# A change to a kernel

A Trainium2 kernel in raw Bass. Each change is traced through the code before it is run; then its result is given, and at the end why.

## The inputs

The reference program's inputs, by name, type and shape:

~~~text
x: float32 [4, 256, 256]
fside_BxSxS_0: float32 [4, 256, 256]
cond_512: float32 [4, 64]
L0_cond_w: float32 [256]
L0_cond_u: float32 [256]
L0_ffn_router: float32 [256, 8]
L0_ffn_w_up_gate: float32 [8, 256, 352]
L0_ffn_w_down: float32 [8, 176, 256]
L0_ffn_shared_w_up_gate: float32 [256, 1408]
L0_ffn_shared_w_down: float32 [704, 256]
L1_cond_w: float32 [256]
L1_cond_u: float32 [256]
L1_ffn_W_up: float32 [256, 256]
L1_ffn_W_down: float32 [256, 256]
L1_ffn_W_gate: float32 [8, 256]
L1_ffn_W_expert: float32 [256, 256]
~~~

## The kernel

This version passes the check below. Parts that the changes do not touch are left out, as marked.

~~~python
from contextlib import ExitStack
import concourse.bass as bass
from concourse import mybir
F32 = mybir.dt.float32
BF16 = mybir.dt.bfloat16
U32 = mybir.dt.uint32
ALU = mybir.AluOpType
ACT = mybir.ActivationFunctionType
AX = mybir.AxisListType
P = 128
B, T, C = 4, 256, 256
CH = C // P
NT = B * T // P
TB = T // P
E, CAP = 8, 320
I, J = 176, 704
IA = 112
IB = I - IA
JC = J // P
JR = J - JC * P
SLOTS = E * CAP
EXP30 = 10686474581524.463
ROUNDS = ((0, 2), (2, 3), (3, 4))
NCHUNK = JC + 1
SPLIT = 4
TURN_AT = {1: 6, 2: 11, 3: 16}
ROUTE_AT = (7, 11, 16)
RANK_AT = (8, 12, 17)
STEPS0_PER_CHUNK = 1
LN1_AT = 11
def adaln_ffn(nc, x_cm, x_tm, k_cm, cond, wu, router, sup, sdn, mup, mdn, l1w, l1e, out):
    slots_in = nc.dram_tensor("slots_in", (SLOTS, C), F32).ap()
    slots_out = nc.dram_tensor("slots_out", (SLOTS, C), F32).ap()
    with ExitStack() as ctx:
        def sb(name, shape, dt=F32):
            return ctx.enter_context(nc.sbuf_tensor(name, shape, dt))
        def sem(name):
            return ctx.enter_context(nc.semaphore(name))
        def sems(name, n):
            return [sem(f"{name}{i}") for i in range(n)]
        k = sb("k", [P, B, CH, T])
        xc = sb("xc", [P, B, CH, T])
        xt = sb("xt", [P, NT, C])
        ek = sb("ek", [P, B, CH, T])
        ekv = sb("ekv", [P, B, CH, T])
        euk = sb("euk", [P, 2, B, CH, T])
# ... lines 47 to 70 left out
        before = sb("before", [P, P], BF16)
        ones = sb("ones", [P, P], BF16)
        iota_e = sb("iota_e", [P, E])
        zero = sb("zero", [P, 512])
        gate_a = sb("gate_a", [P, 2, CAP])
        hid = sb("hid", [P, 2, NCHUNK, T])
        buf = sb("buf", [P, 2, 5, C])
        bufT = sb("bufT", [P, 2, CH, 2 * CAP])
        hidm = sb("hidm", [IA, 2, 2, CAP])
        outb = sb("outb", [P, 2, 3, C])
        got = ek[:].rearrange("p b c t -> p (b c t)").rearrange("p (k n d) -> p k n d", k=2, n=TB * 2)
        got2 = ekv[:].rearrange("p b c t -> p (b c t)").rearrange("p (k n d) -> p k n d", k=2, n=TB * 2)
        lg = sb("lg", [P, NT, E])
        lgm = sb("lgm", [P, NT, E])
        eq = sb("eq", [P, NT, E])
        cand = sb("cand", [P, 2, NT, E])
        oh = sb("oh", [P, 2, NT, E])
        hot = sb("hot", [P, NT, E], BF16)
        ohp = sb("ohp", [P, 2, NT, E])
        top = sb("top", [P, 2, NT])
        first = sb("first", [P, 2, NT])
        eidx = sb("eidx", [P, 2, NT])
        pos = sb("pos", [P, 2, NT])
        posc = sb("posc", [P, 2, NT])
        over = sb("over", [P, 2, NT])
        slot = sb("slot", [P, 2, NT])
        valid = sb("valid", [P, 2, NT])
        put_at = sb("put_at", [P, 2, NT], U32)
        get_at = sb("get_at", [P, 2, NT], U32)
        dtop = sb("dtop", [P, NT])
        dth = sb("dth", [P, NT])
        cw = sb("cw", [P, 2, NT])
        h1 = sb("h1", [P, 2, CH, T])
        hid1 = sb("hid1", [P, 2, CH, T])
# ... lines 105 to 108 left out
        def bank(name):
            return ctx.enter_context(nc.psum_tensor(name, [P, 512], F32))
# ... lines 111 to 121 left out
        for kind, _, j in chunks:
# ... lines 123 to 127 left out
        for l, b in exp_order:
            n_exp += CH + (l == 0) + ((l, b) == (0, 0))
            exp_count[l, b] = n_exp
        EXP0 = [exp_count[0, b] for b in range(B)]
        EXP1 = [exp_count[1, b] for b in range(B)]
        def chunk_before(c):
            need = 0
            for b_ in chunk_banks[c]:
                last = max((i for i in range(c) if b_ in chunk_banks[i]), default=-1)
                need = max(need, last + 1)
            return need
        ld_k, ld_x = sems("ld_k", B), sems("ld_x", B)
        ld_small, ld_cond, ld_router = sem("ld_small"), sem("ld_cond"), sem("ld_router")
        ld_sup, ld_sdn, ld_xt = sems("ld_sup", 3), sem("ld_sdn"), sem("ld_xt")
        ld_mup, ld_mdn = sems("ld_mup", 4), sem("ld_mdn")
        ld_l1 = sem("ld_l1")
        consts = sem("consts")
        zeroed = sem("zeroed")
        prep = sem("prep")
        exp_done = sem("exp_done")
        tanh_done = sem("tanh_done")
        vec = sem("vec")
        h0_ready = sem("h0_ready")
        htp_ready = sem("htp_ready")
        htok_ready = sem("htok_ready")
        lg_ready = sem("lg_ready")
        den_ready = sem("den_ready")
        ln_done = sem("ln_done")
        rec_ready = sem("rec_ready")
        hot_ready = sem("hot_ready")
        pos_ready = sem("pos_ready")
        dtop_ready = sem("dtop_ready")
        dth_ready = sem("dth_ready")
        put_ready = sem("put_ready")
        routed = sem("routed")
        up_ready = sem("up_ready")
# ... lines 164 to 189 left out
        def got_of(b, j, i):
            g = got if b < 2 else got2
            return g[:, j, (b % 2) * TB + i]
        def store_expert(sp, e):
            sp.wait_ge(mo_taken, 2 * (e + 1))
            rows = slots_out[e * CAP:(e + 1) * CAP]
            sp.dma_start(rows[0:2 * P].rearrange("(r p) d -> p r d", p=P), outb[:, e % 2, 0:2]).then_inc(written[e % 2], 16)
            sp.dma_start(rows[2 * P:CAP], outb[0:CAP - 2 * P, e % 2, 2]).then_inc(written[e % 2], 16)
        def ranks(pe, mm, r):
            b0, b1 = ROUNDS[r]
            n0, n1 = b0 * TB, b1 * TB
            pe.wait_ge(hot_ready, r + 1)
            dst = tp[1][:, 64 + n0 * E:64 + n1 * E]
            last = mm(dst, before[:], hot[:, n0:n1], True, n1 == 1)
            for n in range(n1 - 1):
                lo = max(n + 1, n0)
                last = mm(tp[1][:, 64 + lo * E:64 + n1 * E], ones[:], hot[:, n:n + 1].to_broadcast([P, n1 - lo, E]), False, n == n1 - 2)
            last.then_inc(pos_ready, 1)
        @block.sync
        def _(sp):
            sp.dma_start(wu_s[:], wu).then_inc(ld_small, 16)
            sp.dma_start(k[:, 0], k_cm[:, 0]).then_inc(ld_k[0], 16)
            sp.dma_start(cond_s[:], cond.unsqueeze(0).to_broadcast([P, B, 64])).then_inc(ld_cond, 16)
            sp.dma_start(xc[:, 0], x_cm[:, 0]).then_inc(ld_x[0], 16)
            sp.dma_start(turn[:, 0, P:], router[:, 0]).then_inc(ld_router, 16)
# ... lines 215 to 235 left out
            sp.dma_start(l1e_s[:], l1e).then_inc(ld_l1, 16)
            sp.wait_ge(scattered, 16 * 2 * NT)
            for q in range(E // 2):
                if q >= 2:
# ... lines 240 to 246 left out
            for n in range(NT):
                sp.wait_ge(y_done, n + 1)
                sp.dma_start(out[n * P:(n + 1) * P], xt[:, n]).then_inc(stored, 16)
            sp.wait_ge(stored, 16 * NT)
        @block.gpsimd
        def _(pool):
            nc.gpsimd.memset(zero[:], 0.0).then_inc(consts, 1)
            nc.gpsimd.memset(ident[:], 0.0).then_inc(consts, 1)
            nc.gpsimd.memset(ones[:], 1.0).then_inc(consts, 1)
            for e in range(E):
                nc.gpsimd.memset(iota_e[:, e:e + 1], float(e)).then_inc(consts, 1)
            pool.wait_ge(consts, 3 + E)
            nc.gpsimd.affine_select(out=ident[:], in_=ident[:], compare_op=ALU.not_equal, fill=1.0, base=0,
                                    pattern=[[-1, P]], channel_multiplier=1).then_inc(consts, 1)
            for c in range(CH):
                eye = turn[:, c, c * E:c * E + P]
                nc.gpsimd.affine_select(out=eye, in_=zero[:, 0:P], compare_op=ALU.not_equal, fill=1.0, base=0,
                                        pattern=[[-1, P]], channel_multiplier=1).then_inc(consts, 1)
            nc.gpsimd.affine_select(out=before[:], in_=ones[:], compare_op=ALU.is_ge, fill=0.0, base=-1,
                                    pattern=[[1, P]], channel_multiplier=-1).then_inc(consts, 1)
            def cap(a):
                nc.gpsimd.tensor_scalar(a, a, EXP30, 0.0, ALU.min, ALU.max).then_inc(prep, 1)
            for b in range(B):
                pool.wait_ge(exp_done, EXP0[b])
                cap(ek[:, b])
                cap(euk[:, 0, b])
                pool.wait_ge(prep, 4 * b + 1)
                nc.gpsimd.tensor_tensor(ekv[:, b], ek[:, b], k[:, b], ALU.mult).then_inc(prep, 1)
                pool.wait_ge(prep, 4 * b + 2)
                if b >= 2:
                    pool.wait_ge(h0_ready, b - 1)
                nc.gpsimd.tensor_tensor(euv[:, b % 2], euk[:, 0, b], k[:, b], ALU.mult).then_inc(prep, 1)
            for b in range(B):
                pool.wait_ge(exp_done, EXP1[b])
                cap(euk[:, 1, b])
                pool.wait_ge(prep, 4 * B + 2 * b + 1)
                nc.gpsimd.tensor_tensor(k[:, b], euk[:, 1, b], k[:, b], ALU.mult).then_inc(prep, 1)
            pool.wait_ge(zeroed, 160)
            for r, (b0, b1) in enumerate(ROUNDS):
                pool.wait_ge(put_ready, r + 1)
                pool.wait_ge(htok_ready, b1 * TB)
                for n in range(b0 * TB, b1 * TB):
                    for j in range(2):
                        nc.gpsimd.indirect_dma_start(
                            out=slots_in, out_offset=bass.IndirectOffsetOnAxis(ap=put_at[:, j, n:n + 1], axis=0),
                            in_=htok[:, n], in_offset=None, bounds_check=SLOTS - 1, oob_is_err=False).then_inc(scattered, 16)
            pool.wait_ge(written[0], 32 * (E // 2))
            pool.wait_ge(written[1], 32 * (E // 2))
            pool.wait_ge(q1_ready, B)
            pool.wait_ge(routed, len(ROUNDS))
            for b in range(B):
                for i in range(TB):
                    for j in range(2):
                        nc.gpsimd.indirect_dma_start(
                            out=got_of(b, j, i), out_offset=None, in_=slots_out,
                            in_offset=bass.IndirectOffsetOnAxis(ap=get_at[:, j, b * TB + i:b * TB + i + 1], axis=0)).then_inc(gathered[b], 16)
        @block.scalar
        def _(act):
            act.wait_ge(ld_small, 16)
            nc.scalar.activation(ew[:, 0], wu_s[:, 0:2], ACT.Exp).then_inc(exp_done, 1)
            act.wait_ge(exp_done, 1)
            nc.scalar.activation(ew[:, 1], ew[:, 0], ACT.Exp, scale=-1.0).then_inc(exp_done, 1)
            def exps(l, b):
                if l == 0:
                    act.wait_ge(ld_k[b], 16)
                    nc.scalar.activation(ek[:, b], k[:, b], ACT.Exp).then_inc(exp_done, 1)
                for c in range(CH):
                    nc.scalar.activation(euk[:, l, b, c], k[:, b, c], ACT.Exp, bias=wu_s[:, 2 + l, c:c + 1]).then_inc(exp_done, 1)
                if (l, b) == (0, 0):
                    act.wait_ge(vec, 1)
                    nc.scalar.activation(gate_t[:, 0], zsum[:], ACT.Exp, scale=-1.0).then_inc(exp_done, 1)
            def guess0():
                act.wait_ge(den_ready, 1)
                nc.scalar.activation(rden[:], df[:], ACT.Ln).then_inc(ln_done, 1)
                act.wait_ge(ln_done, 1)
                nc.scalar.activation(rden[:], rden[:], ACT.Exp, scale=-1.0).then_inc(rec_ready, 1)
            def guess1():
                act.wait_ge(den_ready, 2 * B)
                nc.scalar.activation(euk[:, 1], ek[:], ACT.Ln).then_inc(ln_done, 1)
                act.wait_ge(ln_done, 2)
                nc.scalar.activation(euk[:, 1], euk[:, 1], ACT.Exp, scale=-1.0).then_inc(rec_ready, 1)
            def tanh_x(b):
                act.wait_ge(ld_x[b], 16)
                nc.scalar.activation(xc[:, b], xc[:, b], ACT.Tanh, scale=0.5).then_inc(tanh_done, 1)
# ... lines 331 to 337 left out
            def turned(b):
                act.wait_ge(htp_ready, b + 1)
                for i in range(TB):
                    rows = tp[i][:, 0:2 * (P + E)].rearrange("p (c d) -> p c d", d=P + E)[:, :, 0:P]
                    nc.scalar.copy(htok[:, b * TB + i].rearrange("p (c d) -> p c d", d=P), rows).then_inc(htok_ready, 1)
                for i in range(TB):
                    nc.scalar.copy(lg[:, b * TB + i], tp[i][:, P:P + E]).then_inc(lg_ready, 1)
            def silu(c):
                act.wait_ge(up_ready, c + 1)
# ... lines 347 to 357 left out
                else:
                    src, dst = bank0[P - IB:P, 0:CAP], gate_a[0:IB, c % 2]
                nc.scalar.activation(dst, src, ACT.Silu).then_inc(silu_ready, 1)
            def take_bufT(q):
                for i in range(3):
                    act.wait_ge(btp_ready, 3 * q + i + 1)
                    n = min(2, 5 - 2 * i)
                    dst = bufT[:, q % 2, :, 2 * i * P:(2 * i + n) * P]
                    src = tp[(3 * q + i) % 2][:, 0:n * CH * P].rearrange("p (c s) -> p c s", c=CH)
                    nc.scalar.copy(dst, src).then_inc(bufT_ready, 1)
            def take_out(e):
                if e >= 2:
                    act.wait_ge(written[e % 2], 32 * (e // 2))
                act.wait_ge(mo_ready, 2 * e + 1)
                nc.scalar.copy(outb[:, e % 2, 0:2], dn[0][:].rearrange("p (r d) -> p r d", r=2)).then_inc(mo_taken, 1)
                act.wait_ge(mo_ready, 2 * e + 2)
                nc.scalar.copy(outb[0:CAP - 2 * P, e % 2, 2], dn[1][0:CAP - 2 * P, 0:C]).then_inc(mo_taken, 1)
            turned(0)
            for c in range(nearly):
# ... lines 377 to 380 left out
                for r, (b0, b1) in enumerate(ROUNDS):
                    if c == ROUTE_AT[r]:
                        act.wait_ge(dtop_ready, r + 1)
                        nc.scalar.activation(dth[:, b0 * TB:b1 * TB], dtop[:, b0 * TB:b1 * TB], ACT.Tanh, scale=0.5).then_inc(dth_ready, 1)
            take_bufT(0)
            for e in range(E):
# ... lines 387 to 397 left out
            def tanh_x1(b):
                act.wait_ge(x1T_ready, b + 1)
                if b >= 2:
                    act.wait_ge(ex_ready, b - 1)
                nc.scalar.activation(h1[:, b % 2], tp[b % 2][:].rearrange("p (c t) -> p c t", c=CH), ACT.Tanh, scale=0.5).then_inc(tanh1_done, 1)
# ... lines 403 to 413 left out
        def _(v):
            ticks = [0]
            def tick(ins):
                ticks[0] += 1
                ins.then_inc(vec, 1)
                return ticks[0]
            def after(n):
                v.wait_ge(vec, n)
            v.wait_ge(ld_cond, 16)
            tick(nc.vector.reduce_sum(zsum[:], cond_s[:], AX.X))
            tick(nc.vector.memset(nb[:, :, T:T + 1], 0.0))
            tick(nc.vector.memset(db[:, :, T:T + 1], 0.0))
            v.wait_ge(exp_done, exp_count[0, 0])
            after(tick(nc.vector.tensor_scalar(gate_t[:, 1], gate_t[:, 0], 1.0, None, ALU.add)))
            after(tick(nc.vector.reciprocal(gate_t[:, 2], gate_t[:, 1])))
# ... lines 429 to 431 left out
            for l in range(2):
                for b in range(B):
                    n = tick(nc.vector.tensor_scalar(decay[:, l, b], ew[:, 1, l], halfp[:, b:b + 1], None, ALU.mult))
            after(n)
            def scans(src, fwd, bwd, dec, b):
                for c in range(CH):
                    d = dec[c].to_broadcast([P, T])
                    tick(nc.vector.tensor_tensor_scan(fwd[:, c], d, src[:, b, c], 0.0, ALU.mult, ALU.add))
                    n = tick(nc.vector.tensor_tensor_scan(rev(bwd[:, c, 0:T]), d, rev(src[:, b, c]), 0.0, ALU.mult, ALU.add))
                after(n)
            def both_ways(fwd, bwd, dec):
                for c in range(CH):
                    n = tick(nc.vector.scalar_tensor_tensor(out=fwd[:, c], in0=bwd[:, c, 1:T + 1], scalar=dec[c],
                                                            in1=fwd[:, c], op0=ALU.mult, op1=ALU.add))
                after(n)
            def newton(den, r0):
                after(tick(nc.vector.tensor_tensor(den, den, r0, ALU.mult)))
                after(tick(nc.vector.scalar_tensor_tensor(out=den, in0=den, scalar=-2.0, in1=r0, op0=ALU.add, op1=ALU.mult)))
            def wkv(l, b, step):
                eu = euk[:, l, b]
                dec = [decay[:, l, b, c:c + 1] for c in range(CH)]
                den, num = (df[:], nf[:]) if l == 0 else (ek[:, b], ekv[:, b])
                pooled = 4 * b if l == 0 else 4 * B + 2 * b
                if step == 0:
                    if l == 0:
                        v.wait_ge(prep, pooled + 1)
                    scans(ek, df, db, dec, b)
                elif step == 1:
                    both_ways(df, db, dec)
                    v.wait_ge(prep, pooled + (2 if l == 0 else 1))
                    after(tick(nc.vector.tensor_tensor(df[:], eu, df[:], ALU.add)))
                    nc.vector.tensor_scalar(den, df[:], 1e-8, None, ALU.max).then_inc(den_ready, 1)
                elif step == 2:
                    if l == 0:
                        v.wait_ge(prep, pooled + 3)
                    scans(ekv, nf, nb, dec, b)
                    both_ways(nf, nb, dec)
                elif step == 3:
                    v.wait_ge(prep, pooled + (4 if l == 0 else 2))
                    after(tick(nc.vector.tensor_tensor(num, nf[:], euv[:, b % 2] if l == 0 else k[:, b], ALU.add)))
                    if l == 0 and b == 0:
                        v.wait_ge(rec_ready, 1)
                        newton(den, rden[:])
                    elif l == 0:
                        v.wait_ge(den_ready, b + 1)
                        after(tick(nc.vector.reciprocal(den, den)))
                elif l == 0:
                    scale = noscale if b == 0 else oscale
                    after(tick(nc.vector.scalar_tensor_tensor(out=nf[:], in0=nf[:], scalar=scale[:, b:b + 1],
                                                              in1=df[:], op0=ALU.mult, op1=ALU.mult)))
                    v.wait_ge(tanh_done, b + 1)
                    nc.vector.scalar_tensor_tensor(out=xc[:, b], in0=xc[:, b], scalar=1.0, in1=nf[:],
                                                   op0=ALU.add, op1=ALU.mult).then_inc(h0_ready, 1)
                    v.wait_ge(h0_ready, b + 1)
                else:
                    if b == 0:
                        v.wait_ge(rec_ready, 2)
                    newton(den, eu)
                    nc.vector.scalar_tensor_tensor(out=eu, in0=num, scalar=noscale[:, b:b + 1],
                                                   in1=den, op0=ALU.mult, op1=ALU.mult).then_inc(q1_ready, 1)
                    v.wait_ge(q1_ready, b + 1)
            def hidden(c):
                v.wait_ge(silu_ready, c + 1)
                banks = [hb[i] for i in chunk_banks[c]]
                kind, b, j = chunks[c]
                if kind == "shared":
                    if b >= 2:
                        v.wait_ge(sh_ready, b - 1)
                    if j < JC:
                        up, g, dst = banks[0][:, T:2 * T], gate_a[:, c % 2, 0:T], hid[:, b % 2, j]
                    else:
                        up, g, dst = banks[0][0:JR, 0:T], gate_a[0:JR, c % 2, 0:T], hid[0:JR, b % 2, j]
                else:
                    e = b
                    if e >= 2:
                        v.wait_ge(mo_ready, 2 * (e - 1))
                    if j == 0:
                        up, g, dst = banks[1][0:IA, 0:CAP], gate_a[0:IA, c % 2], hidm[:, e % 2, 0]
                    else:
                        up, g, dst = banks[0][0:IB, 0:CAP], gate_a[0:IB, c % 2], hidm[0:IB, e % 2, 1]
                nc.vector.tensor_tensor(dst, up, g, ALU.mult).then_inc(hid_ready, 1)
            def take_shared(b):
                v.wait_ge(sh_ready, b + 1)
                if b == 0:
                    v.wait_ge(ld_xt, 16)
                t = xt[:, b * TB:(b + 1) * TB]
                nc.vector.tensor_tensor(t, dn[b % 2][:].rearrange("p (n d) -> p n d", n=TB), t, ALU.add).then_inc(sh_taken, 1)
            def route(r):
                b0, b1 = ROUNDS[r]
                s = slice(b0 * TB, b1 * TB)
                n = (b1 - b0) * TB
                iota = iota_e[:].unsqueeze(1).to_broadcast([P, n, E])
                wide = lambda a: a.unsqueeze(2).to_broadcast([P, n, E])
                if r == 0:
                    v.wait_ge(consts, 7 + E)
                v.wait_ge(lg_ready, b1 * TB)
                for j, src in enumerate((lg, lgm)):
                    after(tick(nc.vector.tensor_reduce(top[:, j, s], src[:, s], AX.X, ALU.max)))
                    after(tick(nc.vector.tensor_tensor(eq[:, s], src[:, s], wide(top[:, j, s]), ALU.is_equal)))
                    after(tick(nc.vector.scalar_tensor_tensor(out=cand[:, j, s], in0=eq[:, s], scalar=-float(E), in1=iota,
                                                              op0=ALU.mult, op1=ALU.add)))
                    after(tick(nc.vector.tensor_reduce(first[:, j, s], cand[:, j, s], AX.X, ALU.min)))
                    after(tick(nc.vector.tensor_tensor(oh[:, j, s], cand[:, j, s], wide(first[:, j, s]), ALU.is_equal)))
                    if j == 0:
                        after(tick(nc.vector.scalar_tensor_tensor(out=lgm[:, s], in0=oh[:, 0, s], scalar=-3e38, in1=lg[:, s],
                                                                  op0=ALU.mult, op1=ALU.add)))
                nc.vector.tensor_tensor(hot[:, s], oh[:, 0, s], oh[:, 1, s], ALU.add).then_inc(hot_ready, 1)
                nc.vector.tensor_tensor(dtop[:, s], top[:, 0, s], top[:, 1, s], ALU.subtract).then_inc(dtop_ready, 1)
                tick(nc.vector.tensor_scalar(eidx[:, :, s], first[:, :, s], float(E), None, ALU.add))
            def place(r):
                b0, b1 = ROUNDS[r]
                s = slice(b0 * TB, b1 * TB)
                v.wait_ge(pos_ready, r + 1)
                counts = tp[0][:, s.start * E:s.stop * E].rearrange("p (n e) -> p n e", e=E)
                tick(nc.vector.tensor_tensor(ohp[:, 0, s], counts, oh[:, 0, s], ALU.mult))
                after(tick(nc.vector.tensor_tensor(ohp[:, 1, s], counts, oh[:, 1, s], ALU.mult)))
                after(tick(nc.vector.tensor_reduce(pos[:, :, s], ohp[:, :, s], AX.X, ALU.add)))
                tick(nc.vector.scalar_tensor_tensor(out=slot[:, :, s], in0=eidx[:, :, s], scalar=float(CAP), in1=pos[:, :, s],
                                                    op0=ALU.mult, op1=ALU.add))
                after(tick(nc.vector.tensor_scalar(over[:, :, s], pos[:, :, s], float(CAP), float(2 * SLOTS), ALU.is_ge, ALU.mult)))
                nc.vector.tensor_tensor(put_at[:, :, s], slot[:, :, s], over[:, :, s], ALU.add).then_inc(put_ready, 1)
                tick(nc.vector.tensor_scalar(posc[:, :, s], pos[:, :, s], float(CAP - 1), None, ALU.min))
                after(tick(nc.vector.tensor_scalar(valid[:, :, s], pos[:, :, s], float(CAP), None, ALU.is_lt)))
                tick(nc.vector.scalar_tensor_tensor(out=get_at[:, :, s], in0=eidx[:, :, s], scalar=float(CAP), in1=posc[:, :, s],
                                                    op0=ALU.mult, op1=ALU.add))
                v.wait_ge(dth_ready, r + 1)
                tick(nc.vector.tensor_scalar(cw[:, 0, s], dth[:, s], 0.5, 0.5, ALU.mult, ALU.add))
                after(tick(nc.vector.tensor_scalar(cw[:, 1, s], dth[:, s], -0.5, 0.5, ALU.mult, ALU.add)))
                nc.vector.tensor_tensor(cw[:, :, s], cw[:, :, s], valid[:, :, s], ALU.mult).then_inc(routed, 1)
            for step in range(5):
                wkv(0, 0, step)
            steps0 = [(0, b, i) for b in range(1, B) for i in range(5)]
            steps1 = [(1, b, i) for b in range(B) for i in range(4)]
            last1 = [(1, b, 4) for b in range(B)]
            for c in range(nearly):
                hidden(c)
                for r in range(len(ROUNDS)):
                    if c == ROUTE_AT[r]:
                        route(r)
                    if c == RANK_AT[r]:
                        place(r)
                if steps0:
                    wkv(*steps0.pop(0))
                elif c > RANK_AT[-1]:
                    wkv(*steps1.pop(0))
                if c < (B - 1) * NCHUNK and c % NCHUNK == NCHUNK - 1:
                    take_shared(c // NCHUNK)
            for c in range(nearly, nlate):
                hidden(c)
                if steps1:
                    wkv(*steps1.pop(0))
                    if steps1 and c % 2 == 0:
                        wkv(*steps1.pop(0))
                elif c - nearly > LN1_AT and last1:
                    wkv(*last1.pop(0))
            for c in range(nlate, nchunks):
                hidden(c)
            def combine(b):
                v.wait_ge(gathered[b], 16 * 2 * TB)
                if b == 0:
                    v.wait_ge(routed, len(ROUNDS))
                v.wait_ge(sh_taken, b + 1)
                for i in range(TB):
                    n_ = b * TB + i
                    n = tick(nc.vector.scalar_tensor_tensor(out=xt[:, n_], in0=got_of(b, 0, i), scalar=cw[:, 0, n_:n_ + 1],
                                                            in1=xt[:, n_], op0=ALU.mult, op1=ALU.add))
                after(n)
                for i in range(TB):
                    n_ = b * TB + i
                    nc.vector.scalar_tensor_tensor(out=xt[:, n_], in0=got_of(b, 1, i), scalar=cw[:, 1, n_:n_ + 1],
                                                   in1=xt[:, n_], op0=ALU.mult, op1=ALU.add).then_inc(x1_ready, 1)
            def gate_x1(b):
                v.wait_ge(tanh1_done, b + 1)
                nc.vector.scalar_tensor_tensor(out=h1[:, b % 2], in0=h1[:, b % 2], scalar=1.0, in1=euk[:, 1, b],
                                               op0=ALU.add, op1=ALU.mult).then_inc(h1_ready, 1)
            combine(0)
            gate_x1(0)
            take_shared(B - 1)
            combine(1)
            for b in range(B):
# ... lines 612 to 616 left out
                after(n)
                nc.vector.tensor_tensor(dtop1[:, b], top1[:, b, :, 0], top1[:, b, :, 1], ALU.subtract).then_inc(dtop1_ready, 1)
                if b + 2 < B:
                    combine(b + 2)
# ... lines 621 to 630 left out
                for i in range(TB):
                    n_ = b * TB + i
                    v.wait_ge(y_ready, n_ + 1)
                    nc.vector.tensor_tensor(xt[:, n_], dn[i][:, 0:C], xt[:, n_], ALU.add).then_inc(y_done, 1)
        @block.tensor
        def _(pe):
            def mm(dst, w, m, first, last):
                return nc.tensor.matmul(dst, w, m, start=first, stop=last)
            def turn_rows(b):
                pe.wait_ge(h0_ready, b + 1)
                if b >= 1:
                    pe.wait_ge(lg_ready, b * TB)
                for r in range(1, len(ROUNDS)):
                    if b == ROUNDS[r][0]:
                        pe.wait_ge(put_ready, r)
                for i in range(TB):
                    for c in range(CH):
                        at = c * P
                        last = nc.tensor.matmul(tp[i][:, at:at + P + E], xc[:, b, c, i * P:(i + 1) * P], turn[:, c],
                                                start=c == 0, stop=c == CH - 1, skip_group_check=True)
                last.then_inc(htp_ready, 1)
            def shared_up(u):
                _, b, j = chunks[u]
# ... lines 654 to 658 left out
                for half in range(2 if j < JC else 1):
                    for c in range(CH):
                        wcols = 2 * P if j < JC else 2 * JR
                        at = j * CH * 2 * P + c * wcols + half * P
                        last = mm(bank_[:, half * T:half * T + T], sup_s[:, at:at + P], xc[:, b, c], c == 0, c == CH - 1)
                last.then_inc(up_ready, 1)
            def shared_down(b):
                if b == 0:
                    pe.wait_ge(ld_sdn, 32)
                pe.wait_ge(hid_ready, (b + 1) * NCHUNK if b < B - 1 else nchunks)
                if b >= 2:
                    pe.wait_ge(sh_taken, b - 1)
                if b == B - 1:
                    pe.wait_ge(mo_taken, 2 * E)
                for i in range(TB):
                    for j in range(NCHUNK):
                        rows = P if j < JC else JR
                        last = mm(dn[b % 2][:, i * C:(i + 1) * C], hid[0:rows, b % 2, j, i * P:(i + 1) * P], sdn_s[0:rows, j],
                                  j == 0, j == NCHUNK - 1)
                last.then_inc(sh_ready, 1)
            def ranks(r):
                b0, b1 = ROUNDS[r]
                n0, n1 = b0 * TB, b1 * TB
                pe.wait_ge(hot_ready, r + 1)
                pe.wait_ge(lg_ready, b1 * TB)
                mm(tp[0][:, n0 * E:n1 * E], before[:], hot[:, n0:n1], True, n1 == 1)
                for n in range(n1 - 1):
                    lo = max(n + 1, n0)
                    last = mm(tp[0][:, lo * E:n1 * E], ones[:], hot[:, n:n + 1].to_broadcast([P, n1 - lo, E]), False, n == n1 - 2)
                last.then_inc(pos_ready, 1)
            pe.wait_ge(consts, 7 + E)
            pe.wait_ge(ld_router, 32)
            turn_rows(0)
            for u in range(nearly):
                for b, at in TURN_AT.items():
                    if u == at:
                        turn_rows(b)
                shared_up(u)
                for r in range(len(ROUNDS)):
                    if u == RANK_AT[r]:
                        ranks(r)
                if u < (B - 1) * NCHUNK and u % NCHUNK == NCHUNK - 1:
                    shared_down(u // NCHUNK)
            def slots_T(q):
                pe.wait_ge(ld_buf[q], 16)
                for i in range(3):
                    t = 3 * q + i
                    if t >= 2:
                        pe.wait_ge(bufT_ready, t - 1)
                    else:
                        pe.wait_ge(routed, len(ROUNDS))
                    n = min(2, 5 - 2 * i)
                    for c in range(CH):
                        for s in range(n):
                            at = (c * n + s) * P
                            last = nc.tensor.transpose(tp[t % 2][:, at:at + P], buf[:, q % 2, 2 * i + s, c * P:(c + 1) * P], ident[:])
                    last.then_inc(btp_ready, 1)
            def expert_up(e):
                if e % 2 == 0:
                    pe.wait_ge(ld_mup[e // 2], 16)
                pe.wait_ge(bufT_ready, 3 * (e // 2) + 3)
                for j in range(2):
                    u = nearly + 2 * e + j
                    pe.wait_ge(hid_ready, chunk_before(u))
                    for half in range(2 - j):
                        at, m = (half * IA, IA) if j == 0 else (2 * IA, 2 * IB)
                        for c in range(CH):
                            last = mm(hb[chunk_banks[u][half]][0:m, 0:CAP], mup_s[:, e, c, at:at + m],
                                      bufT[:, (e // 2) % 2, c, (e % 2) * CAP:(e % 2 + 1) * CAP], c == 0, c == CH - 1)
                    last.then_inc(up_ready, 1)
            def expert_down(e):
                if e == 0:
# ... lines 731 to 733 left out
                for r in range(3):
                    m = min(P, CAP - r * P)
                    if e >= 1 and r != 1:
                        pe.wait_ge(mo_taken, 2 * (e - 1) + (1 if r == 0 else 2))
                    for j, rows in enumerate((IA, IB)):
                        last = mm(dn[r // 2][0:m, (r % 2) * C:(r % 2 + 1) * C], hidm[0:rows, e % 2, j, r * P:r * P + m],
                                  mdn_s[0:rows, e, j], j == 0, j == 1)
                    if r >= 1:
                        last.then_inc(mo_ready, 1)
            slots_T(0)
            for e in range(E):
# ... lines 745 to 752 left out
            def turn_x1(b):
                if b >= 2:
                    pe.wait_ge(tanh1_done, b - 1)
                for i in range(TB):
                    pe.wait_ge(x1_ready, b * TB + i + 1)
                    for c in range(CH):
                        last = nc.tensor.transpose(tp[b % 2][:, c * T + i * P:c * T + (i + 1) * P], xt[:, b * TB + i, c * P:(c + 1) * P], ident[:])
                last.then_inc(x1T_ready, 1)
            pe.wait_ge(ld_l1, 32)
            pe.wait_ge(bufT_ready, 3 * (E // 2))
            turn_x1(0)
            shared_down(B - 1)
            for b in range(B):
# ... lines 766 to 768 left out
                for o in range(CH):
                    for c in range(CH):
                        last = mm(hb[b % 2][:, o * T:(o + 1) * T], l1_s[:, 0, c, o * P:(o + 1) * P], h1[:, b % 2, c], c == 0, c == CH - 1)
                last.then_inc(up1_ready, 1)
                if b + 1 < B:
                    turn_x1(b + 1)
# ... lines 775 to 778 left out
                for i in range(TB):
                    for c in range(CH):
                        last = mm(hb[2 + i][:, 0:C + E], h1[:, b % 2, c, i * P:(i + 1) * P], l1e_s[:, c], c == 0, c == CH - 1)
                last.then_inc(ex_ready, 1)
                pe.wait_ge(relu_done, b + 1)
                for i in range(TB):
                    for c in range(CH):
                        last = mm(dn[i][:, 0:C], hid1[:, b % 2, c, i * P:(i + 1) * P], l1_s[:, 1, c], c == 0, c == CH - 1)
                    last.then_inc(y_ready, 1)
def rev(a):
    return a[:, ::-1]
# ... lines 790 to 793 left out
    def channels(a):
        return a.transpose(2, 0, 1).reshape(CH, P, B, T).transpose(1, 2, 0, 3)
    def rows(w):
        return w.reshape(CH, P, -1).transpose(1, 0, 2)
# ... lines 798 to 817 left out
def kernel(**inputs):
    import numpy as np
    import concourse.bacc as bacc
    from concourse.bass_utils import run_bass_kernel_spmd
    arrays = {n: np.ascontiguousarray(a) for n, a in _lay_out(**{n: np.asarray(a) for n, a in inputs.items()}).items()}
    nc = bacc.Bacc("TRN2", target_bir_lowering=False, num_devices=1)
    args = {n: nc.dram_tensor(n, a.shape, F32, kind="ExternalInput").ap() for n, a in arrays.items()}
    out = nc.dram_tensor("out", (B * T, C), F32, kind="ExternalOutput").ap()
    adaln_ffn(nc, **args, out=out)
    r = run_bass_kernel_spmd(nc, [arrays], core_ids=[0])
    return r.results[0]["out"].reshape(B, T, C)
~~~

## The check

Each version is built for the chip and then run in the instruction-level simulator with its race detector on. The run must end, and the outputs must be finite and agree with the reference within bounds. A version can fail by a data race, a semaphore race, a deadlock, NaN or inf, wrong values, a read of memory that it has not written, or a refusal by the build. The simulator fills memory that was never written with NaN and refuses most reads of bytes that still belong to an earlier tile.

## Change 1, to the kernel above

~~~diff
--- before.py
+++ after.py
@@ -26,7 +26,9 @@
 TURN_AT = {1: 6, 2: 11, 3: 16}
 ROUTE_AT = (7, 11, 16)
 RANK_AT = (8, 12, 17)
-STEPS0_PER_CHUNK = 1
+STEPS0 = (1, 1, 1, 1, 1, 0, 1, 2, 1, 1, 1, 1, 1, 2)
+CAP1_AT = (9, 11, 13, 15)
+DOWN_BEHIND = (7, 13, 19)
 LN1_AT = 11
 def adaln_ffn(nc, x_cm, x_tm, k_cm, cond, wu, router, sup, sdn, mup, mdn, l1w, l1e, out):
     slots_in = nc.dram_tensor("slots_in", (SLOTS, C), F32).ap()
@@ -81,14 +83,11 @@
         got = ek[:].rearrange("p b c t -> p (b c t)").rearrange("p (k n d) -> p k n d", k=2, n=TB * 2)
         got2 = ekv[:].rearrange("p b c t -> p (b c t)").rearrange("p (k n d) -> p k n d", k=2, n=TB * 2)
         lg = sb("lg", [P, NT, E])
-        lgm = sb("lgm", [P, NT, E])
-        eq = sb("eq", [P, NT, E])
-        cand = sb("cand", [P, 2, NT, E])
+        top8 = sb("top8", [P, NT, 8])
+        idx8 = sb("idx8", [P, NT, 8], U32)
         oh = sb("oh", [P, 2, NT, E])
         hot = sb("hot", [P, NT, E], BF16)
         ohp = sb("ohp", [P, 2, NT, E])
-        top = sb("top", [P, 2, NT])
-        first = sb("first", [P, 2, NT])
         eidx = sb("eidx", [P, 2, NT])
         pos = sb("pos", [P, 2, NT])
         posc = sb("posc", [P, 2, NT])
@@ -143,6 +142,7 @@
         ld_l1 = sem("ld_l1")
         consts = sem("consts")
         zeroed = sem("zeroed")
+        capped = sem("capped")
         prep = sem("prep")
         exp_done = sem("exp_done")
         tanh_done = sem("tanh_done")
@@ -264,22 +264,15 @@
                                         pattern=[[-1, P]], channel_multiplier=1).then_inc(consts, 1)
             nc.gpsimd.affine_select(out=before[:], in_=ones[:], compare_op=ALU.is_ge, fill=0.0, base=-1,
                                     pattern=[[1, P]], channel_multiplier=-1).then_inc(consts, 1)
-            def cap(a):
-                nc.gpsimd.tensor_scalar(a, a, EXP30, 0.0, ALU.min, ALU.max).then_inc(prep, 1)
             for b in range(B):
-                pool.wait_ge(exp_done, EXP0[b])
-                cap(ek[:, b])
-                cap(euk[:, 0, b])
-                pool.wait_ge(prep, 4 * b + 1)
+                pool.wait_ge(capped, b + 1)
                 nc.gpsimd.tensor_tensor(ekv[:, b], ek[:, b], k[:, b], ALU.mult).then_inc(prep, 1)
-                pool.wait_ge(prep, 4 * b + 2)
                 if b >= 2:
                     pool.wait_ge(h0_ready, b - 1)
                 nc.gpsimd.tensor_tensor(euv[:, b % 2], euk[:, 0, b], k[:, b], ALU.mult).then_inc(prep, 1)
             for b in range(B):
-                pool.wait_ge(exp_done, EXP1[b])
-                cap(euk[:, 1, b])
-                pool.wait_ge(prep, 4 * B + 2 * b + 1)
+                pool.wait_ge(capped, B + b + 1)
+                pool.wait_ge(prep, 2 * B)
                 nc.gpsimd.tensor_tensor(k[:, b], euk[:, 1, b], k[:, b], ALU.mult).then_inc(prep, 1)
             pool.wait_ge(zeroed, 160)
             for r, (b0, b1) in enumerate(ROUNDS):
@@ -293,7 +286,7 @@
             pool.wait_ge(written[0], 32 * (E // 2))
             pool.wait_ge(written[1], 32 * (E // 2))
             pool.wait_ge(q1_ready, B)
-            pool.wait_ge(routed, len(ROUNDS))
+            pool.wait_ge(routed, 1)
             for b in range(B):
                 for i in range(TB):
                     for j in range(2):
@@ -444,6 +437,14 @@
                     n = tick(nc.vector.scalar_tensor_tensor(out=fwd[:, c], in0=bwd[:, c, 1:T + 1], scalar=dec[c],
                                                             in1=fwd[:, c], op0=ALU.mult, op1=ALU.add))
                 after(n)
+            def cap(l, b):
+                if l == 0:
+                    v.wait_ge(exp_done, EXP0[b])
+                    tick(nc.vector.tensor_scalar(ek[:, b], ek[:, b], EXP30, None, ALU.min))
+                else:
+                    v.wait_ge(exp_done, EXP1[b])
+                nc.vector.tensor_scalar(euk[:, l, b], euk[:, l, b], EXP30, None, ALU.min).then_inc(capped, 1)
+                v.wait_ge(capped, l * B + b + 1)
             def newton(den, r0):
                 after(tick(nc.vector.tensor_tensor(den, den, r0, ALU.mult)))
                 after(tick(nc.vector.scalar_tensor_tensor(out=den, in0=den, scalar=-2.0, in1=r0, op0=ALU.add, op1=ALU.mult)))
@@ -451,23 +452,24 @@
                 eu = euk[:, l, b]
                 dec = [decay[:, l, b, c:c + 1] for c in range(CH)]
                 den, num = (df[:], nf[:]) if l == 0 else (ek[:, b], ekv[:, b])
-                pooled = 4 * b if l == 0 else 4 * B + 2 * b
+                pooled = 2 * (b + 1) if l == 0 else 2 * B + b + 1
                 if step == 0:
-                    if l == 0:
-                        v.wait_ge(prep, pooled + 1)
+                    if l == 0 and b == 0:
+                        cap(0, 0)
                     scans(ek, df, db, dec, b)
+                    if l == 0 and b + 1 < B:
+                        cap(0, b + 1)
                 elif step == 1:
                     both_ways(df, db, dec)
-                    v.wait_ge(prep, pooled + (2 if l == 0 else 1))
                     after(tick(nc.vector.tensor_tensor(df[:], eu, df[:], ALU.add)))
                     nc.vector.tensor_scalar(den, df[:], 1e-8, None, ALU.max).then_inc(den_ready, 1)
                 elif step == 2:
                     if l == 0:
-                        v.wait_ge(prep, pooled + 3)
+                        v.wait_ge(prep, pooled - 1)
                     scans(ekv, nf, nb, dec, b)
                     both_ways(nf, nb, dec)
                 elif step == 3:
-                    v.wait_ge(prep, pooled + (4 if l == 0 else 2))
+                    v.wait_ge(prep, pooled)
                     after(tick(nc.vector.tensor_tensor(num, nf[:], euv[:, b % 2] if l == 0 else k[:, b], ALU.add)))
                     if l == 0 and b == 0:
                         v.wait_ge(rec_ready, 1)
@@ -520,44 +522,44 @@
                 b0, b1 = ROUNDS[r]
                 s = slice(b0 * TB, b1 * TB)
                 n = (b1 - b0) * TB
-                iota = iota_e[:].unsqueeze(1).to_broadcast([P, n, E])
-                wide = lambda a: a.unsqueeze(2).to_broadcast([P, n, E])
                 if r == 0:
                     v.wait_ge(consts, 7 + E)
-                v.wait_ge(lg_ready, b1 * TB)
-                for j, src in enumerate((lg, lgm)):
-                    after(tick(nc.vector.tensor_reduce(top[:, j, s], src[:, s], AX.X, ALU.max)))
-                    after(tick(nc.vector.tensor_tensor(eq[:, s], src[:, s], wide(top[:, j, s]), ALU.is_equal)))
-                    after(tick(nc.vector.scalar_tensor_tensor(out=cand[:, j, s], in0=eq[:, s], scalar=-float(E), in1=iota,
-                                                              op0=ALU.mult, op1=ALU.add)))
-                    after(tick(nc.vector.tensor_reduce(first[:, j, s], cand[:, j, s], AX.X, ALU.min)))
-                    after(tick(nc.vector.tensor_tensor(oh[:, j, s], cand[:, j, s], wide(first[:, j, s]), ALU.is_equal)))
-                    if j == 0:
-                        after(tick(nc.vector.scalar_tensor_tensor(out=lgm[:, s], in0=oh[:, 0, s], scalar=-3e38, in1=lg[:, s],
-                                                                  op0=ALU.mult, op1=ALU.add)))
+                for i in range(s.start, s.stop):
+                    v.wait_ge(lg_ready, i + 1)
+                    last = tick(nc.vector.max(top8[:, i], lg[:, i]))
+                after(last)
+                for i in range(s.start, s.stop):
+                    last = tick(nc.vector.max_index(idx8[:, i], top8[:, i], lg[:, i]))
+                nc.vector.tensor_tensor(dtop[:, s], top8[:, s, 0], top8[:, s, 1], ALU.subtract).then_inc(dtop_ready, 1)
+                after(last)
+                after(tick(nc.vector.tensor_copy(eidx[:, :, s], idx8[:, s, 0:2].rearrange("p n j -> p j n"))))
+                iota = iota_e[:].unsqueeze(1).to_broadcast([P, n, E])
+                for j in range(2):
+                    last = tick(nc.vector.tensor_tensor(oh[:, j, s], eidx[:, j, s].unsqueeze(2).to_broadcast([P, n, E]), iota, ALU.is_equal))
+                after(last)
                 nc.vector.tensor_tensor(hot[:, s], oh[:, 0, s], oh[:, 1, s], ALU.add).then_inc(hot_ready, 1)
-                nc.vector.tensor_tensor(dtop[:, s], top[:, 0, s], top[:, 1, s], ALU.subtract).then_inc(dtop_ready, 1)
-                tick(nc.vector.tensor_scalar(eidx[:, :, s], first[:, :, s], float(E), None, ALU.add))
             def place(r):
                 b0, b1 = ROUNDS[r]
                 s = slice(b0 * TB, b1 * TB)
                 v.wait_ge(pos_ready, r + 1)
                 counts = tp[0][:, s.start * E:s.stop * E].rearrange("p (n e) -> p n e", e=E)
-                tick(nc.vector.tensor_tensor(ohp[:, 0, s], counts, oh[:, 0, s], ALU.mult))
-                after(tick(nc.vector.tensor_tensor(ohp[:, 1, s], counts, oh[:, 1, s], ALU.mult)))
+                for j in range(2):
+                    last = tick(nc.vector.tensor_tensor(ohp[:, j, s], counts, oh[:, j, s], ALU.mult))
+                after(last)
                 after(tick(nc.vector.tensor_reduce(pos[:, :, s], ohp[:, :, s], AX.X, ALU.add)))
                 tick(nc.vector.scalar_tensor_tensor(out=slot[:, :, s], in0=eidx[:, :, s], scalar=float(CAP), in1=pos[:, :, s],
                                                     op0=ALU.mult, op1=ALU.add))
                 after(tick(nc.vector.tensor_scalar(over[:, :, s], pos[:, :, s], float(CAP), float(2 * SLOTS), ALU.is_ge, ALU.mult)))
                 nc.vector.tensor_tensor(put_at[:, :, s], slot[:, :, s], over[:, :, s], ALU.add).then_inc(put_ready, 1)
-                tick(nc.vector.tensor_scalar(posc[:, :, s], pos[:, :, s], float(CAP - 1), None, ALU.min))
-                after(tick(nc.vector.tensor_scalar(valid[:, :, s], pos[:, :, s], float(CAP), None, ALU.is_lt)))
-                tick(nc.vector.scalar_tensor_tensor(out=get_at[:, :, s], in0=eidx[:, :, s], scalar=float(CAP), in1=posc[:, :, s],
+            def fetch():
+                tick(nc.vector.tensor_scalar(posc[:], pos[:], float(CAP - 1), None, ALU.min))
+                after(tick(nc.vector.tensor_scalar(valid[:], pos[:], float(CAP), None, ALU.is_lt)))
+                tick(nc.vector.scalar_tensor_tensor(out=get_at[:], in0=eidx[:], scalar=float(CAP), in1=posc[:],
                                                     op0=ALU.mult, op1=ALU.add))
-                v.wait_ge(dth_ready, r + 1)
-                tick(nc.vector.tensor_scalar(cw[:, 0, s], dth[:, s], 0.5, 0.5, ALU.mult, ALU.add))
-                after(tick(nc.vector.tensor_scalar(cw[:, 1, s], dth[:, s], -0.5, 0.5, ALU.mult, ALU.add)))
-                nc.vector.tensor_tensor(cw[:, :, s], cw[:, :, s], valid[:, :, s], ALU.mult).then_inc(routed, 1)
+                v.wait_ge(dth_ready, len(ROUNDS))
+                tick(nc.vector.tensor_scalar(cw[:, 0], dth[:], 0.5, 0.5, ALU.mult, ALU.add))
+                after(tick(nc.vector.tensor_scalar(cw[:, 1], dth[:], -0.5, 0.5, ALU.mult, ALU.add)))
+                nc.vector.tensor_tensor(cw[:], cw[:], valid[:], ALU.mult).then_inc(routed, 1)
             for step in range(5):
                 wkv(0, 0, step)
             steps0 = [(0, b, i) for b in range(1, B) for i in range(5)]
@@ -570,12 +572,16 @@
                         route(r)
                     if c == RANK_AT[r]:
                         place(r)
-                if steps0:
+                    if c == RANK_AT[r] + 1 and r == len(ROUNDS) - 1:
+                        fetch()
+                for _ in range(STEPS0[c] if c < len(STEPS0) else 0):
                     wkv(*steps0.pop(0))
-                elif c > RANK_AT[-1]:
+                if c in CAP1_AT:
+                    cap(1, CAP1_AT.index(c))
+                if not steps0 and c > RANK_AT[-1]:
                     wkv(*steps1.pop(0))
-                if c < (B - 1) * NCHUNK and c % NCHUNK == NCHUNK - 1:
-                    take_shared(c // NCHUNK)
+                if c in DOWN_BEHIND:
+                    take_shared(DOWN_BEHIND.index(c))
             for c in range(nearly, nlate):
                 hidden(c)
                 if steps1:
@@ -589,7 +595,7 @@
             def combine(b):
                 v.wait_ge(gathered[b], 16 * 2 * TB)
                 if b == 0:
-                    v.wait_ge(routed, len(ROUNDS))
+                    v.wait_ge(routed, 1)
                 v.wait_ge(sh_taken, b + 1)
                 for i in range(TB):
                     n_ = b * TB + i
@@ -697,8 +703,8 @@
                 for r in range(len(ROUNDS)):
                     if u == RANK_AT[r]:
                         ranks(r)
-                if u < (B - 1) * NCHUNK and u % NCHUNK == NCHUNK - 1:
-                    shared_down(u // NCHUNK)
+                if u in DOWN_BEHIND:
+                    shared_down(DOWN_BEHIND.index(u))
             def slots_T(q):
                 pe.wait_ge(ld_buf[q], 16)
                 for i in range(3):
@@ -706,7 +712,7 @@
                     if t >= 2:
                         pe.wait_ge(bufT_ready, t - 1)
                     else:
-                        pe.wait_ge(routed, len(ROUNDS))
+                        pe.wait_ge(put_ready, len(ROUNDS))
                     n = min(2, 5 - 2 * i)
                     for c in range(CH):
                         for s in range(n):
~~~

### Trace

1. The hunks, in diff order.
   - Constants: `STEPS0`, `CAP1_AT`, `DOWN_BEHIND` replace `STEPS0_PER_CHUNK`.
   - Buffers: `lgm`, `eq`, `cand`, `top`, `first` go; `top8` and `idx8` come. Per partition, 1152 bytes go and 512 come.
   - Semaphore `capped` is new.
   - gpsimd: both caps leave. `prep` now counts 2 per b in layer 0 and 1 per b in layer 1. The gather waits `routed` 1.
   - vector: `cap(l, b)` is new, `wkv` has new `prep` values, `route` uses `max`/`max_index`, and `place` is split, with `fetch()` running once.
   - vector and tensor loops: steps and shared downs are rescheduled.
   - `combine` waits `routed` 1, and `slots_T` waits `put_ready` 3.

2. Count `prep`. Pool increments once for `ekv[:, b]` and once for `euv[:, b % 2]`: b=0 gives 1 and 2, b=1 gives 3 and 4, b=3 gives 7 and 8. With `pooled = 2 * (b + 1)`, step 2 waits 2b+1 (`ekv` done) and step 3 waits 2b+2 (`euv` done). Layer 1 gives 9 to 12, and `2 * B + b + 1` gives 9 to 12. The counts agree. Each Q7 core takes Pool instructions in FIFO order, so a later one cannot finish first and supply an earlier count.

3. Is `capped` reached in the order Pool assumes? `cap(0, 0)` and `cap(0, 1)` run in step 0 of b=0; `cap(0, 2)` runs in step 0 of b=1; `cap(0, 3)` runs in step 0 of b=2. Running sums of `STEPS0` are 1,2,3,4,5,5,6,8,9,10,11,12,13,15. The sixth item, (0,2,0), therefore runs at c=6. `CAP1_AT` starts at c=9, so counts 1 to 4 are layer 0 and 5 to 8 are layer 1. The sum of 15 equals `len(steps0)`, so no pop hits an empty list.

4. Does `capped` cover the cap of `ek`? That instruction only ticks `vec`; the following one on `euk` increments `capped`. The Trainium skill says VectorE is a strict FIFO and that a later operation starts once the pipe has emptied, but warns that DRAIN does not protect a same-engine read immediately behind its write. Here the `euk` cap stands between, and `v.wait_ge(capped, l * B + b + 1)` precedes the scan. Pool's read of `ek` follows the later instruction's completion. Ordered.

5. Are the WAR hazards on `k` and `euk` kept? Layer 1 writes `k[:, b]` after `capped` B+b+1, which follows ACT's reads in `exps(1, b)` through `EXP1[b]`, and after `prep` 8, which follows Pool's own reads. V has waited `prep` 2b+2 before layer 1 overwrites `ek[:, b]` and `ekv[:, b]`. `euv` still waits `h0_ready` b-1: b=2 needs 1, b=3 needs 2. `guess1` overwrites `euk[:, 1]` after `den_ready` 8, which does not itself cover Pool's multiplication for b=3. The call of `guess1` is in left-out lines; the old step 1 waited only for the cap of b=3, so the edit removes no wait for that multiplication either.

6. Can V now wait for an Exp that ACT cannot reach? `cap(0, 1)` waits `EXP0[1]` before V issues `den_ready` 1, which `guess0` needs. The calls of `exps` and `guess0`, and `exp_order`, are left out, so a cycle is not shown. `cap(0, 2)` waits at c=0, and `cap(1, 0)` at c=9. The same lines decide those. `tanh_done` 4 is met at c=13 rather than c=14; its call is left out too. Residual doubt stays here.

7. Run `route(0)`, s = 0:4. V waits `lg_ready` 1, 2, 3, 4, and ACT's increments are in tile order. `max` takes eight logits into `top8[:, i]`; `after(last)` precedes `max_index`. `dtop` reads `top8` after that wait. `after(last)` precedes the copy of `idx8[:, s, 0:2]` to [P,2,4] fp32. The one-hot compare uses `iota_e` 0 to 7, guarded by `consts`. All bytes read are written first: round 1 takes 4:6, round 2 takes 6:8. The old index was `first + E`, also 0 to 7, so `eidx` keeps its meaning.

8. Removed lower bound: Exp is never negative, so `min` with `EXP30` alone still bounds it; the `max` with 0 changed nothing.

9. `fetch()` runs at c=18, after `place(2)` at c=17, when all 8 columns of `pos` and `eidx` exist. `dth_ready` 3 comes from ACT at c=16. `get_at` ticks before the `after` on `cw[:, 1]`, so `routed` 1 covers it. Pool's gather and `combine` wait 1, matching the single increment. Any further wait on `routed` would be in left-out lines; none is printed.

10. `slots_T` overwrites `tp[0]` and `tp[1]`. Is `put_ready` 3 enough? V's last PSUM reads in `place` are the two `ohp` products, waited for before `put_at`. `ranks(2)` had waited `lg_ready` 8, so ACT's copies are done as well. No bank overlap.

11. Shared downs at 7, 13, 19. PE at u=7 waits `hid_ready` 6, supplied by `hidden(5)`. V at c=12 needs `sh_ready` 1, given at u=7; at c=18 it needs 2, given at u=13. `shared_down(2)` at u=19 waits `sh_taken` 1, from c=7, and reads `hid[:, 0]`, which chunks 18 onward (b=3) do not touch. V's `take_shared(2)` at c=19 gets `sh_ready` 3 from PE at u=19, whose `hid_ready` 18 comes from `hidden(17)`. This needs `nearly` of at least 20; its definition is left out, though old code already used c above 17. The wait before `expert_down(0)` is left out.

12. Turn schedule: u=6 needs `h0_ready` 2, made at c=4. u=11 needs 3, whose tenth item runs at c=9, and `put_ready` 1 from c=8. u=16 needs 4, whose item 15 runs at c=13, and `put_ready` 2 from c=12. Every producer sits in an earlier chunk. No cycle in the printed loops.

13. Weighing: the printed counts, reads and overwrites all close. The riskiest new access is Pool's read of `ek` behind a cap that does not itself increment `capped`; the later `euk` cap's increment and `pool.wait_ge(capped, b + 1)` close it. The remaining risk is deadlock through ACT order or `nearly`, neither shown. The forecast is a pass.

Verdict before the run: it passes the check (chance of passing: 76 in 100).

### Result

The version passed the check.

## Why change 1 passed

A near version deadlocked:

~~~text
DeadlockException: Deadlock detected!
simulate(): machine quiescent with 42 timeline(s) still parked — deadlock:
  core 0 I-1242: parked on SemWait { wait: SyncWait { sync_type: semaphore, id: 144, ant_name: Some("hid_ready"), wait_mode: sem_ge_imm, wait_value: Some(6), wait_reg: None }, receive_overhead_ns: 29 }
  core 0 I-176: parked on SemWait { wait: SyncWait { sync_type: semaphore, id: 124, ant_name: Some("capped"), wait_mode: sem_ge_imm, wait_value: Some(5), wait_reg: None }, receive_overhead_ns: 8 }
[cut]
~~~

From that version to this one:

~~~diff
--- before.py
+++ after.py
@@ -28,5 +28,5 @@
 RANK_AT = (8, 12, 17)
 STEPS0 = (1, 1, 1, 1, 1, 0, 1, 2, 1, 1, 1, 1, 1, 2)
-CAP1_AT = (4, 8, 12, 14)
+CAP1_AT = (9, 11, 13, 15)
 DOWN_BEHIND = (7, 13, 19)
 LN1_AT = 11
~~~

The place most easily broken is `capped`: one semaphore counts both layers, and `v.wait_ge(capped, l * B + b + 1)` assumes all four layer-0 caps come before any layer-1 cap. `cap(0, 3)` is issued in step 0 of b=2, the sixth item of `steps0`, which `STEPS0` runs at c=6. `CAP1_AT = (9, 11, 13, 15)` puts `cap(1, 0)` at c=9, when `capped` is already 4, so its own increment makes 5.

The near version had `CAP1_AT = (4, 8, 12, 14)`. At c=4 only `cap(0, 0)`, `cap(0, 1)` and `cap(0, 2)` have run, so `cap(1, 0)` raises `capped` to 4 while the vector queue waits for 5. The increment that would make 5 sits behind that wait. The message shows I-176 parked on `capped` at 5. It names no engine: the vector wait and Pool's `pool.wait_ge(capped, B + b + 1)` for b=0 both ask for that value, and either one parked there shows that `capped` stopped at 4. The vector queue has by then run `hidden(0)` to `hidden(4)`, so `hid_ready` is 5, and I-1242 on `hid_ready` 6 is likely `shared_down(0)` at u=7.

The deciding rule, that a counted wait is never met by an increment that sits behind it in the waiting engine's own queue, comes from the code and the message.

The trace in hindsight. Step 3 decided it: it ran the sums of `STEPS0`, placed (0,2,0) at c=6 and set `CAP1_AT` at c=9 after it. The final step names the read of `ek` as riskiest instead, but step 3 had already closed the real place. 

Step 6, and the size of `nearly` in step 11, rested on left-out lines, as did the call of `guess1` in step 5. For the simulator, the pass settles that ACT's order makes no cycle and that the three shared downs run to an end. It reports no race between `guess1` and Pool's multiplication for b=3; no printed wait orders them directly. A chip run: not run.

To carry over. When one semaphore counts increments from two interleaved schedules, run both schedules by hand and check that every wait's value is reached by increments that do not sit behind it, above all where the waiting engine is also the one that increments.
